# A change to a kernel

A Trainium2 kernel in Tile for eight cores. Each change is traced through the code before it is run; then its result is given, and at the end why.

## The inputs

From the reference program:

~~~python
kernel_name = 'mk_adaln_d1_jaxref_r8_351b4a'
~~~

The reference program's inputs, by name, type and shape, before any split over the cores:

~~~text
L0_attn_x: bfloat16 [4, 512, 128]
L0_attn_Wq: bfloat16 [128, 128]
L0_attn_bq: bfloat16 [128]
L0_attn_Wk: bfloat16 [128, 128]
L0_attn_bk: bfloat16 [128]
L0_attn_Wv: bfloat16 [128, 128]
L0_attn_bv: bfloat16 [128]
L0_attn_Wo: bfloat16 [128, 128]
L0_attn_bo: bfloat16 [128]
L0_attn_Wrf: bfloat16 [1, 16, 8, 64]
L0_ffn_Wqkv: bfloat16 [6, 128, 3072]
L0_ffn_q_scale: bfloat16 [6, 64]
L0_ffn_k_scale: bfloat16 [6, 64]
L0_ffn_Wo: bfloat16 [6, 1024, 128]
L0_ffn_ln_g: bfloat16 [6, 128]
L0_ffn_ln_b: bfloat16 [6, 128]
L0_ffn_W1: bfloat16 [6, 128, 682]
L0_ffn_b1: bfloat16 [6, 682]
L0_ffn_W2: bfloat16 [6, 341, 128]
L0_ffn_b2: bfloat16 [6, 128]
L0_c: bfloat16 [4, 128]
L0_wmod: bfloat16 [128, 768]
~~~

## The kernel

This version passes the check below. Parts that the changes do not touch are left out, as marked.

~~~python
import ml_dtypes
import numpy as np
import concourse.bass as bass
import concourse.tile as tile
from concourse import mybir
F32 = mybir.dt.float32
BF16 = mybir.dt.bfloat16
ALU = mybir.AluOpType
ACT = mybir.ActivationFunctionType
L = 6
H = 16
T = 256
HB = 34
W = T + HB
NK = T + 33
EPS_LN = 1e-5
INNER = 341
RG = [list(range(8))]
def input_shard_spec():
    return {}
def _tables():
    f = np.arange(32)
# ... lines 23 to 25 left out
    def tab(t, sign):
        t = np.asarray(t, np.float64)
        ang = t[None, :] * inv[:, None]
        s = sc[:, None] ** (sign * (t - 111.0)[None, :] / 16.0)
        r = np.stack([np.cos(ang) * s, -np.sin(ang) * s, np.sin(ang) * s], 1)
        return np.tile(r, (4, 1, 1))
# ... lines 32 to 34 left out
def _masks():
    m = np.zeros((2, 32, 128), np.float32)
    i = np.arange(32)[:, None]
    a = np.arange(64)[None, :]
    m[:, :, 0:64] = np.where((a >= i) & (a <= i + 32), 0.0, -1e30)
    m[0, 0, 64:96] = -1e30
    return np.tile(m, (1, 4, 1))
# ... lines 42 to 45 left out
    def tab(t, sign):
        t = np.asarray(t, np.float64)[:, None]
        s = sc[None, :] ** (sign * (t - 48.0) / 16.0)
        return np.stack([np.cos(t * inv) * s, np.sin(t * inv) * s], 1)
# ... lines 50 to 73 left out
    for cc in range(8):
# ... lines 75 to 88 left out
def kernel(tc, ins, outs):
# ... lines 90 to 93 left out
    with es:
        cp = es.enter_context(tc.tile_pool(name="cp", bufs=1))
        e2 = contextlib.ExitStack()
        wk = e2.enter_context(tc.tile_pool(name="wk", bufs=2))
        wk3 = e2.enter_context(tc.tile_pool(name="wk3", bufs=3))
        ps = e2.enter_context(tc.tile_pool(name="ps", bufs=1, space=bass.MemoryType.PSUM))
        def bankA():
            return ps.tile([128, 512], F32, name="bankA", bufs=2)
        def bankM():
            return ps.tile([128, 512], F32, name="bankM", bufs=2)
        bS = ps.tile([128, 2, 512], F32, name="bS")
        bO = ps.tile([128, 2, 512], F32, name="bO")
        V = nc.vector
        class _Act:
            def __init__(self):
                self.pre = None
                self.seen = []
            def _dep(self, inst, to):
                tc.add_manual_dep(inst.ins, to.ins.name, mybir.DependencyInfo(mybir.DependencyClass.NoSync, mybir.DependencyReason.DATA), reason="function set order")
            def load(self, name):
                p = nc.scalar.preload_act_table_set(name)
                for i in self.seen:
                    self._dep(p, i)
                self.pre, self.seen = p, []
            def _run(self, i, func=None):
                if func in (ACT.Square, ACT.Identity, ACT.Copy):
                    return i
                if self.pre is not None:
                    self._dep(i, self.pre)
                self.seen.append(i)
                return i
            def activation(self, **kw):
                return self._run(nc.scalar.activation(**kw), kw["func"])
            def copy(self, **kw):
                return self._run(nc.scalar.copy(**kw), ACT.Copy)
        S = _Act()
        G = nc.gpsimd
        MM = nc.tensor.matmul
        pid = nc.partition_id()
        half = pid % 2
        slot = (pid // 2) * 2
        x4 = cp.tile([128, 4, 128], BF16, name="x4")
# ... lines 136 to 140 left out
        cbf = cp.tile([128, cn.shape[1]], BF16, name="cbf")
        nc.scalar.dma_start(out=cbf[:], in_=cdram[:, :])
        def C(n):
            o, w = co[n]
            return cbf[:, o:o + w]
        ident = C("ident")
        b32 = C("b32")
        den = C("den")
        ti, te = C("ti"), C("te")
        hmask = C("hmask").rearrange("p (g m) -> p g m", g=8)
        def load(name, shape, ap, eng=None):
            t = cp.tile(shape, BF16, name=name)
            (eng or nc.sync).dma_start(out=t[:], in_=ap)
            return t
        cvec = load("cvec", [128, 1], ins["L0_c"][bass.ds(pid // 2, 1), :].rearrange("o p -> p o"), nc.gpsimd)
        wmod = load("wmod", [128, 768], ins["L0_wmod"][:, :], nc.scalar)
        wa = cp.tile([128, 4, 128], BF16, name="wa")
# ... lines 158 to 160 left out
        rows4 = cp.tile([4, 128], BF16, name="rows4")
        for j, n in enumerate(("bq", "bk", "bv", "bo")):
            nc.sync.dma_start(out=rows4[j:j + 1, :], in_=ins["L0_attn_" + n].rearrange("(o p) -> o p", o=1))
        bvrow = load("bvrow", [1, 128], ins["L0_attn_bv"].rearrange("(o p) -> o p", o=1))
        md = nc.inline_tensor(_masks().astype(ml_dtypes.bfloat16))
        mask = cp.tile([128, 128], BF16, name="mask")
        nc.gpsimd.dma_start(out=mask[:], in_=md[bass.ds(half, 1), :, :].rearrange("o p q -> p (o q)"))
        fl = np.zeros((2, 128, 1), np.float32)
        fl[1] = 1.0
        fd = nc.inline_tensor(fl)
        flag = cp.tile([128, 1], F32, name="flag")
        nc.gpsimd.dma_start(out=flag[:], in_=fd[bass.ds(half, 1), :, :].rearrange("o p q -> p (o q)"))
        r6 = cp.tile([6, 128 * 3 + 682], BF16, name="r6")
        o = 0
        ro = {}
        for n, w in (("ln_g", 128), ("ln_b", 128), ("b2", 128), ("b1", 682)):
            nc.sync.dma_start(out=r6[:, o:o + w], in_=ins["L0_ffn_" + n][:, :])
            ro[n] = o
            o += w
        qs6 = cp.tile([6, 2, 64], BF16, name="qs6")
        for qk, n in enumerate(("q_scale", "k_scale")):
            nc.sync.dma_start(out=qs6[:, qk, :], in_=ins["L0_ffn_" + n][:, :])
        td = nc.inline_tensor(_tables())
        tabf = cp.tile([128, 6 * 256 + 3 * 37], F32, name="tabf")
        wqkv = cp.tile([128, L, 3072], BF16, name="wqkv")
        wo = cp.tile([128, L, 8, 128], BF16, name="wo")
        w1 = cp.tile([128, L, 682], BF16, name="w1")
        w2 = cp.tile([128, L, 3, 128], BF16, name="w2")
        for l in range(L):
            nc.sync.dma_start(out=wqkv[:, l, :], in_=ins["L0_ffn_Wqkv"][l])
            if l == 0:
                nc.sync.dma_start(out=tabf[:], in_=td[:, :])
            nc.sync.dma_start(out=w1[:, l, :], in_=ins["L0_ffn_W1"][l])
            nc.sync.dma_start(out=wo[:, l], in_=ins["L0_ffn_Wo"][l].rearrange("(c r) d -> r c d", r=128))
            nc.sync.dma_start(out=w2[:, l, 0:2, :], in_=ins["L0_ffn_W2"][l, 0:256].rearrange("(c r) d -> r c d", r=128))
            nc.sync.dma_start(out=w2[0:85, l, 2, :], in_=ins["L0_ffn_W2"][l, 256:341])
        tab = tabf[:, 0:1536].rearrange("p (a b) -> p a b", a=6)
        tabh = tabf[:, 1536:].rearrange("p (a b) -> p a b", a=3)
        Vz = [cp.tile([128, 4, 1024], BF16, name="Vz0")]
        epsc = cp.tile([128, 1], F32, name="epsc")
        V.memset(epsc[:], EPS_LN)
        tiny = cp.tile([128, 1], F32, name="tiny")
        V.memset(tiny[:], 2.0 ** -64)
        SET = "natural_log_exp_and_others"
        S.load(SET)
        def modulation(cvec, T_, mps):
            c0 = T_([128, 1], F32, "mc0")
            V.tensor_scalar(out=c0[:], in0=cvec[:], scalar1=-80.0, scalar2=None, op0=ALU.max)
            th = T_([128, 1], F32, "th")
            nc.scalar.activation(out=th[:], in_=c0[:], func=ACT.Exp, scale=-1.0)
            th1 = T_([128, 1], F32, "th1")
            V.tensor_scalar(out=th1[:], in0=th[:], scalar1=1.0, scalar2=None, op0=ALU.add)
            th2 = T_([128, 1], F32, "th2")
            V.reciprocal(out=th2[:], in_=th1[:])
            sc_ = T_([128, 1], BF16, "sc_")
            V.tensor_tensor(out=sc_[:], in0=th2[:], in1=cvec[:], op=ALU.mult)
            for j in range(6):
                MM(mps[:, j:j + 1], lhsT=wmod[:, j * 128:(j + 1) * 128], rhs=sc_[:], start=True, stop=True)
            mod = T_([128, 6], F32, "mod")
            V.tensor_copy(out=mod[:], in_=mps[:, 0:6])
            modp = T_([128, 6], F32, "modp")
            V.tensor_scalar(out=modp[:], in0=mod[:], scalar1=1.0, scalar2=None, op0=ALU.add)
            gsg = T_([128, 6], F32, "gsg")
            V.tensor_scalar(out=gsg[:], in0=mod[:], scalar1=0.0, scalar2=2.0, op0=ALU.is_ge, op1=ALU.mult)
            gab = T_([128, 6], F32, "gab")
            V.scalar_tensor_tensor(out=gab[:], in0=mod[:], scalar=-1.0, in1=mod[:], op0=ALU.mult, op1=ALU.max)
            V.tensor_scalar(out=gab[:], in0=gab[:], scalar1=0.25, scalar2=None, op0=ALU.max)
            gg = T_([128, 6], F32, "gg")
            V.scalar_tensor_tensor(out=gg[:], in0=gsg[:], scalar=-1.0, in1=gab[:], op0=ALU.add, op1=ALU.mult)
            return mod, modp, gg
        mod, modp, gg = modulation(cvec, lambda sh, dt, n: cp.tile(sh, dt, name=n), bankA())
        sa, ca, ga = mod[:, 0:1], modp[:, 1:2], gg[:, 2:3]
        sb, cb, gb = mod[:, 3:4], modp[:, 4:5], gg[:, 5:6]
        hT = cp.tile([128, 512], BF16, name="hT")
        xT = cp.tile([128, W], F32, name="xT")
        ph = bankA()
        px = bankA()
        mv = cp.tile([128, 4, V.BN_AGGR_DIM], F32, name="mv")
        lg = cp.tile([128, 4], F32, name="lg")
        rs = cp.tile([128, 4], F32, name="rs")
        for j in range(4):
            sn = wk.tile([128, V.BN_STATS_DIM], F32, name="sn")
            V.bn_stats(out=sn[:], in_=x4[:, j, :])
            V.bn_aggr(out=mv[:, j, :], in_=sn[:])
        S.activation(out=lg[:], in_=mv[:, :, 1], func=ACT.Ln, bias=epsc[:])
        S.activation(out=rs[:], in_=lg[:], func=ACT.Exp, scale=-0.5)
        for j in range(4):
            xn = wk.tile([128, 128], BF16, name="xn")
            V.tensor_scalar(out=xn[:], in0=x4[:, j, :], scalar1=mv[:, j, 0:1], scalar2=rs[:, j:j + 1], op0=ALU.subtract, op1=ALU.mult)
            MM(ph[:, j * 128:(j + 1) * 128], lhsT=xn[:], rhs=ident, start=True, stop=True)
            MM(px[:, j * 128:(j + 1) * 128], lhsT=x4[:, j, :], rhs=ident, start=True, stop=True)
        S.activation(out=hT[:], in_=ph[:], func=ACT.Identity, scale=ca, bias=sa)
        wps = bankA()
        for j in range(4):
            MM(wps[:, j * 128:(j + 1) * 128], lhsT=wa[:, j, :], rhs=ident, start=True, stop=True)
        wT = cp.tile([128, 4, 128], BF16, name="wT")
        V.tensor_copy(out=wT[:], in_=wps[:].rearrange("p (a b) -> p a b", a=4))
        aps_ = bankM()
        MM(aps_[:, 0:4], lhsT=rows4[:], rhs=ident[0:4, 0:4], start=True, stop=True)
        veca = cp.tile([128, 4], F32, name="veca")
        V.tensor_copy(out=veca[:], in_=aps_[:, 0:4])
        onesr = cp.tile([1, 128], BF16, name="onesr")
        V.memset(onesr[:], 1.0)
        MM(aps_[:, 128:256], lhsT=onesr[:], rhs=bvrow[:], start=True, stop=True)
        bvr = cp.tile([128, 128], F32, name="bvr")
        V.tensor_copy(out=bvr[:], in_=aps_[:, 128:256])
        gbo = cp.tile([128, 1], F32, name="gbo")
        V.tensor_tensor(out=gbo[:], in0=veca[:, 3:4], in1=ga, op=ALU.mult)
        V.tensor_scalar(out=xT[:], in0=px[:, 222:512], scalar1=gbo[:], scalar2=None, op0=ALU.add)
        big = wk.tile([128, 8192], BF16, name="big", bufs=1)
        wbd = big[:, 4096:5120].rearrange("p (a b) -> p a b", a=16)
        bmask = C("bmask")
        V.tensor_tensor(out=wbd, in0=wrf[:].unsqueeze(1).to_broadcast([128, 16, 64]),
                        in1=bmask.unsqueeze(2).to_broadcast([128, 16, 64]), op=ALU.mult)
        wbf = big[:, 4096:5120]
        kps = bankA()
        MM(kps[:], lhsT=wT[:, 1, :], rhs=hT[:], start=True, stop=True)
        kT = cp.tile([128, 512], BF16, name="kT")
        V.tensor_scalar(out=kT[:], in0=kps[:], scalar1=veca[:, 1:2], scalar2=None, op0=ALU.add)
        ksq = cp.tile([128, 512], BF16, name="ksq")
        S.activation(out=ksq[:], in_=kps[:], func=ACT.Square, bias=veca[:, 1:2])
        eps_ = bankM()
        for j in range(4):
            MM(eps_[:, j * 16:(j + 1) * 16], lhsT=ksq[:, j * 128:(j + 1) * 128], rhs=bmask, start=True, stop=True)
        va = cp.tile([128, 4, 144], BF16, name="va")
        S.activation(out=va[:, :, 128:144], in_=eps_[:, 0:64].rearrange("p (a b) -> p a b", a=4), func=ACT.Exp, scale=-0.5)
        vp = bankA()
        for j in range(4):
            MM(vp[:, j * 128:(j + 1) * 128], lhsT=hT[:, j * 128:(j + 1) * 128], rhs=wT[:, 2, :], start=True, stop=True)
        vt = cp.tile([128, 4, 128], BF16, name="vt")
        V.tensor_tensor(out=vt[:], in0=vp[:].rearrange("p (a b) -> p a b", a=4), in1=bvr[:].unsqueeze(1).to_broadcast([128, 4, 128]), op=ALU.add)
        V.tensor_tensor(out=va[:, :, 0:128].rearrange("p a (h d) -> p a h d", h=16), in0=vt[:].rearrange("p a (h d) -> p a h d", h=16),
                        in1=va[:, :, 128:144].unsqueeze(3).to_broadcast([128, 4, 16, 8]), op=ALU.mult)
        alpha = big[:, 0:4096].rearrange("p (a b) -> p a b", a=4)
        for j in range(4):
            for hh in range(2):
                lp = bankM()
                MM(lp[:], lhsT=kT[:, j * 128:(j + 1) * 128], rhs=wbf[:, hh * 512:(hh + 1) * 512], start=True, stop=True)
                S.activation(out=alpha[:, j, hh * 512:(hh + 1) * 512], in_=lp[:], func=ACT.Exp)
        qps = bankA()
        MM(qps[:, 0:W], lhsT=wT[:, 0, :], rhs=hT[:, 222:512], start=True, stop=True)
        qT = cp.tile([128, W], BF16, name="qT")
        V.tensor_scalar(out=qT[:], in0=qps[:, 0:W], scalar1=veca[:, 0:1], scalar2=None, op0=ALU.add)
        vps = bankA()
        col = 0
        place = {}
# ... lines 307 to 310 left out
        CH = [(0, 128), (128, 128), (256, 85)]
# ... lines 312 to 317 left out
        vec = cp.tile([128, col], F32, name="vec")
        b1c = place["b1", 0, 0]
        V.tensor_copy(out=vec[:, 0:b1c], in_=vps[:, 0:b1c])
        lnb16 = cp.tile([128, 6], BF16, name="lnb16")
        V.tensor_copy(out=lnb16[:], in_=vps[:, place["ln_b"]:place["ln_b"] + 6])
        def b1v(t):
            return t[:, b1c:b1c + 36].rearrange("p (a c l) -> p a c l", a=2, c=3)
# ... lines 325 to 327 left out
        qr6 = cp.tile([6, 2, 2, 4, 32], BF16, name="qr6")
# ... lines 329 to 334 left out
        scal = cp.tile([128, L, 2, 2], F32, name="scal")
        V.tensor_copy(out=scal[:], in_=sps[:, 0:24].rearrange("p (k x l) -> p l k x", k=2, x=2))
        def vcol(key, l):
            return vec[:, place[key] + l: place[key] + l + 1]
        D = cp.tile([128, 8], F32, name="D")
        Db = cp.tile([128, 8], BF16, name="Db")
        nbd = big[:, 6144:7168].rearrange("p (a b) -> p a b", a=8)
        dbd = big[:, 7168:8192].rearrange("p (a b) -> p a b", a=8)
        phi = wk.tile([128, 8, W], BF16, name="phi", tag="KR")
# ... lines 344 to 354 left out
        V.tensor_copy(out=Db[:], in_=D[:])
# ... lines 356 to 364 left out
        rza = cp.tile([128, 1], F32, name="rza")
        V.reciprocal(out=rza[:], in_=za[:, 0:1])
        zfs = cp.tile([128, W], F32, name="zfs")
        V.tensor_scalar(out=rza[:], in0=rza[:], scalar1=2.0 ** -24, scalar2=None, op0=ALU.mult)
        V.tensor_scalar(out=zfs[:], in0=zf[:, 0:W], scalar1=1e-6 * 2.0 ** -24, scalar2=None, op0=ALU.mult)
        V.scalar_tensor_tensor(out=zfs[:], in0=dn[:, 0:W], scalar=rza[:], in1=zfs[:], op0=ALU.mult, op1=ALU.add)
        S.activation(out=zfs[:], in_=zfs[:], func=ACT.Ln)
        rdn = cp.tile([128, W], F32, name="rdn")
        S.activation(out=rdn[:], in_=zfs[:], func=ACT.Exp, scale=-1.0)
        ctx = cp.tile([128, W], BF16, name="ctx")
        V.scalar_tensor_tensor(out=ctx[:], in0=nm[:, 0:W], scalar=rza[:], in1=rdn[:], op0=ALU.mult, op1=ALU.mult)
        op_ = bankA()
        MM(op_[:, 0:W], lhsT=wT[:, 3, :], rhs=ctx[:], start=True, stop=True)
        AXX = mybir.AxisListType.X
        def chk_a():
            w2s = cp.tile([128, 64], BF16, name="w2s")
# ... lines 381 to 383 left out
            mxs = cp.tile([128, 3], F32, name="mxs")
            V.memset(mxs[:], 0.0)
            V.tensor_reduce(out=mxs[:, 0:1], in_=va[:, :, 128:144], axis=mybir.AxisListType.XY, op=ALU.min)
            V.tensor_reduce(out=mxs[0:64, 1:2], in_=wn[0:64, 0:16], axis=AXX, op=ALU.max)
            V.tensor_reduce(out=mxs[:, 2:3], in_=zfc[:], axis=AXX, op=ALU.max, apply_absolute_value=True)
            ok = cp.tile([128, 1], F32, name="ok")
            V.tensor_scalar(out=ok[:], in0=mxs[:, 0:1], scalar1=9e-27, scalar2=None, op0=ALU.is_ge)
            V.scalar_tensor_tensor(out=ok[:], in0=mxs[:, 1:2], scalar=53.0, in1=ok[:], op0=ALU.is_le, op1=ALU.mult)
            V.scalar_tensor_tensor(out=ok[:], in0=mxs[:, 2:3], scalar=42.6, in1=ok[:], op0=ALU.is_le, op1=ALU.mult)
            V.scalar_tensor_tensor(out=ok[:], in0=zac[:], scalar=1e9, in1=ok[:], op0=ALU.is_le, op1=ALU.mult)
            V.scalar_tensor_tensor(out=ok[:], in0=zac[:], scalar=1e-9, in1=ok[:], op0=ALU.is_ge, op1=ALU.mult)
            return ok
        zfc = cp.tile([128, W], F32, name="zfc")
        S.activation(out=zfc[:], in_=zf[:, 0:W], func=ACT.Ln, scale=2.0 ** -24)
        zac = cp.tile([128, 1], F32, name="zac")
        V.tensor_copy(out=zac[:], in_=za[:, 0:1])
        x1b = cp.tile([128, W], BF16, name="x1b")
        V.scalar_tensor_tensor(out=x1b[:], in0=op_[:, 0:W], scalar=ga, in1=xT[:], op0=ALU.mult, op1=ALU.add)
        x1 = cp.tile([128, W], F32, name="x1")
        V.scalar_tensor_tensor(out=x1[:], in0=op_[:, 0:W], scalar=ga, in1=xT[:], op0=ALU.mult, op1=ALU.add)
        def lnorm(src, src_bf, n, out_fn):
            cps = bankM()
            MM(cps[:, 0:n], lhsT=C("cen"), rhs=src_bf, start=True, stop=True)
            mp = cps if n <= 256 else bankA()
            MM(mp[:, 512 - n:512], lhsT=C("mean"), rhs=src_bf, start=True, stop=True)
            sq = wk.tile([128, W], BF16, name="sqln")
            S.activation(out=sq[:, 0:n], in_=cps[:, 0:n], func=ACT.Square)
            xc = wk.tile([128, W], F32, name="xc", bufs=1)
            V.tensor_tensor(out=xc[:, 0:n], in0=src, in1=mp[:, 512 - n:512], op=ALU.subtract)
            MM(cps[:, 0:n], lhsT=C("mean"), rhs=sq[:, 0:n], start=True, stop=True)
            S.activation(out=cps[:, 0:n], in_=cps[:, 0:n], func=ACT.Ln, bias=epsc[:])
            rstd = wk.tile([128, W], F32, name="rstd", bufs=1)
            S.activation(out=rstd[:, 0:n], in_=cps[:, 0:n], func=ACT.Exp, scale=-0.5)
            out_fn(xc[:, 0:n], rstd[:, 0:n])
        ysh = cp.tile([128, T + 1], F32, name="ysh")
        ysb = wk.tile([128, W], BF16, name="ysb")
        V.memset(ysh[0:64, T:T + 1], 0.0)
        V.memset(ysb[0:64, W - 1:W], 0.0)
        sbf = cp.tile([128, 1], F32, name="sbf")
        V.tensor_tensor(out=sbf[:], in0=flag[:], in1=sb, op=ALU.mult)
        def fin0(xc, rstd):
            t_ = wk.tile([128, W], F32, name="t_", bufs=1)
            V.scalar_tensor_tensor(out=t_[:], in0=xc, scalar=cb, in1=rstd, op0=ALU.mult, op1=ALU.mult)
            V.tensor_scalar(out=ysb[0:64, 33:W - 1], in0=t_[0:64, HB:W], scalar1=sb[0:64], scalar2=None, op0=ALU.add)
            V.tensor_scalar(out=ysb[64:128, HB:W], in0=t_[64:128, HB:W], scalar1=sb[64:128], scalar2=None, op0=ALU.add)
            V.tensor_scalar(out=t_[:, 0:HB], in0=t_[:, 0:HB], scalar1=flag[:], scalar2=sbf[:], op0=ALU.mult, op1=ALU.add)
            G.tensor_copy(out=ysb[0:64, 0:33], in_=t_[0:64, 1:HB])
            G.tensor_copy(out=ysb[64:128, 0:HB], in_=t_[64:128, 0:HB])
            S.activation(out=ysh[0:64, 0:T], in_=t_[0:64, HB:W], func=ACT.Identity, bias=sb[0:64])
            S.activation(out=ysh[64:128, 1:T + 1], in_=t_[64:128, HB:W], func=ACT.Identity, bias=sb[64:128])
        lnorm(x1[:], x1b[:], W, fin0)
        b1f = cp.tile([128, 36], F32, name="b1f")
        def b1prep(l):
            bp = bankM()
            for part in range(2):
                for ci, (c0, cw) in enumerate(CH):
                    k = part * 3 + ci
                    MM(bp[0:cw, k:k + 1], lhsT=w1[:, l, part * INNER + c0: part * INNER + c0 + cw], rhs=lnb16[:, l:l + 1], start=True, stop=True)
            bo_ = b1f[:, l * 6:l * 6 + 6].rearrange("p (a c) -> p a c", a=2)
            bi_ = bp[:, 0:6].rearrange("p (a c) -> p a c", a=2)
            V.tensor_tensor(out=bo_[:, :, 0:2], in0=bi_[:, :, 0:2], in1=b1v(vec)[:, :, 0:2, l], op=ALU.add)
            V.tensor_tensor(out=bo_[0:85, :, 2], in0=bi_[0:85, :, 2], in1=b1v(vec)[0:85, :, 2, l], op=ALU.add)
        GSET = "gelu_and_others"
        Vz.append(cp.tile([128, 4, 1024], BF16, name="Vz1"))
        st = [dict() for _ in range(L + 1)]
        st[0]["ysb"] = ysb
        x1g = cp.tile([128, T], F32, name="x1g")
        gb2 = cp.tile([128, 1], F32, name="gb2")
        xo = cp.tile([128, T], BF16, name="xo")
        mine = [cp.tile([128, 264], BF16, name="mine0"), cp.tile([128, 128], BF16, name="mine1")]
        every = [None, None]
        def finish(c, fin):
            t0, n = FC[c]
            V.scalar_tensor_tensor(out=xo[:, t0:t0 + n], in0=fin, scalar=gb, in1=x1g[:, t0:t0 + n], op0=ALU.mult, op1=ALU.add)
            tp = bankM()
            m = mine[c]
            if c == 0:
                MM(tp[:, 0:128], lhsT=xo[:, 0:128], rhs=ident, start=True, stop=True)
                MM(tp[0:1, 128:256], lhsT=xo[:, 128:129], rhs=ident, start=True, stop=True)
                V.tensor_copy(out=m[:, 0:128], in_=tp[:, 0:128])
                V.tensor_copy(out=m[0:1, 128:256], in_=tp[0:1, 128:256])
            else:
                MM(tp[0:127, 0:128], lhsT=xo[:, 129:256], rhs=ident, start=True, stop=True)
                V.tensor_copy(out=m[0:127, :], in_=tp[0:127, 0:128])
            w = 264 - 136 * c
            ev = wk.tile([128, 8, w], BF16, name="ev", tag="KR")
            every[c] = ev
            with tc.collective(replica_groups=RG, shared_outs=[ev[:]], sems=1) as cc:
                (recv,) = cc.sems
                inc = cc.remote_dma_broadcast_einops(ev[:], m[:], remote_sem=recv, repeat="R p f -> S p R f")
                cc.wait_inc(recv, inc, acquire=[ev[:]])
            od = out.rearrange("b s d -> (b s) d").rearrange("(r t) d -> t r d", r=8)
            if c == 0:
                nc.sync.dma_start(out=od[0:128], in_=ev[:, :, 0:128])
                nc.scalar.dma_start(out=od[128:129], in_=ev[0:1, :, 128:256])
            else:
                nc.sync.dma_start(out=od[129:256], in_=ev[0:127])
        def prep(l):
            E = V if l == 0 else G
            wp = wk.tile([128, 2, 4, 2, 128], BF16, name="wp")
            tl = wk.tile([128, 2, 4, 256], BF16, name="tl")
            th_ = wk.tile([128, 4, 37], BF16, name="th_")
            for qk in (1, 0):
                for X in range(2):
                    E.tensor_copy(out=wp[:, qk, :, X, :].rearrange("p g (h f) -> p g h f", h=4),
                                  in_=wqkv[:, l, qk * 1024:(qk + 1) * 1024].rearrange("p (g h x f) -> p g h x f", g=4, h=4, x=2)[:, :, :, X, :])
            for qk in (1, 0):
                sX = scal[:, l, qk, :].unsqueeze(2)
                sR = scal[:, l, qk, ::-1].unsqueeze(2)
                G.tensor_tensor(out=tl[:, qk, 0:2, :], in0=tab[:, qk * 3:qk * 3 + 1, :].to_broadcast([128, 2, 256]), in1=sX.to_broadcast([128, 2, 256]), op=ALU.mult)
                G.tensor_tensor(out=tl[:, qk, 2:4, :], in0=tab[:, qk * 3 + 1:qk * 3 + 3, :], in1=sR.to_broadcast([128, 2, 256]), op=ALU.mult)
                h0, hn = (0, 35) if qk else (35, 2)
                G.tensor_tensor(out=th_[:, 0:2, h0:h0 + hn], in0=tabh[:, 0:1, h0:h0 + hn].to_broadcast([128, 2, hn]), in1=sX.to_broadcast([128, 2, hn]), op=ALU.mult)
                G.tensor_tensor(out=th_[:, 2:4, h0:h0 + hn], in0=tabh[:, 1:3, h0:h0 + hn], in1=sR.to_broadcast([128, 2, hn]), op=ALU.mult)
            d = st[l]
            d["wp"], d["tl"], d["th"] = wp, tl, th_
            d["KR"] = wk.tile([128, 4, 2, NK], BF16, name="KR", tag="KR")
            d["QR"] = wk.tile([128, 4, 2, T], BF16, name="QR")
        TC = [(2, 128), (130, 126)]
        FC = [(0, 129), (129, 127)]
        def QK(l, c, gp, qk):
            d = st[l]
            t0, n = TC[c]
            pa = bankA()
            pv = pa[:].rearrange("p (x t) -> p x t", x=2)[:, :, 0:2 * n]
            for gi in range(2):
                for X in range(2):
                    MM(pv[:, X, gi * n:(gi + 1) * n], lhsT=d["wp"][:, qk, gp * 2 + gi, X, :], rhs=d["ysb"][:, 33 + t0:33 + t0 + n], start=True, stop=True)
            raw = wk3.tile([128, 2, 256], BF16, name="raw")
            S.copy(out=raw[:, :, 0:2 * n], in_=pv)
            sq = wk3.tile([128, 2, 256], BF16, name="sq")
            V.tensor_tensor(out=sq[:, :, 0:2 * n], in0=raw[:, :, 0:2 * n], in1=raw[:, :, 0:2 * n], op=ALU.mult)
            nps = bankM()
            nv = nps[:, 0:2 * n]
            for X in range(2):
                MM(nv, lhsT=b32, rhs=sq[:, X, 0:2 * n], start=(X == 0), stop=(X == 1))
            S.activation(out=nv, in_=nv, func=ACT.Ln, scale=2.0 ** 24, bias=tiny[:])
            rr = wk3.tile([128, 256], BF16, name="rr")
            S.activation(out=rr[:, 0:2 * n], in_=nv, func=ACT.Exp, scale=-0.5)
            V.tensor_scalar(out=rr[:, 0:2 * n], in0=rr[:, 0:2 * n], scalar1=1e12 * 2.0 ** -12, scalar2=None, op0=ALU.min)
            p1 = wk3.tile([128, 2, 256], BF16, name="p1")
            p2 = wk3.tile([128, 2, 256], BF16, name="p2")
            def v4(t):
                return t[:, :, 0:2 * n].rearrange("p x (g t) -> p x g t", g=2)
            dst = d["KR"][:, gp * 2:gp * 2 + 2, :, 33 + t0:33 + t0 + n] if qk else d["QR"][:, gp * 2:gp * 2 + 2, :, t0:t0 + n]
            tb = d["tl"][:, qk, :, t0:t0 + n]
            (G if qk else V).tensor_tensor(out=v4(p1), in0=v4(raw), in1=tb[:, 0:2, :].unsqueeze(2).to_broadcast([128, 2, 2, n]), op=ALU.mult)
            V.tensor_tensor(out=v4(p2), in0=v4(raw[:, ::-1, :]), in1=tb[:, 2:4, :].unsqueeze(2).to_broadcast([128, 2, 2, n]), op=ALU.mult)
            V.tensor_tensor(out=p2[:, :, 0:2 * n], in0=p1[:, :, 0:2 * n], in1=p2[:, :, 0:2 * n], op=ALU.add)
            V.tensor_tensor(out=dst.rearrange("p g x t -> p x g t"), in0=v4(p2),
                            in1=rr[:, 0:2 * n].rearrange("p (g t) -> p g t", g=2).unsqueeze(1).to_broadcast([128, 2, 2, n]), op=ALU.mult)
        def VV(l, b, hh, eng):
            pv = bankA()
            for par in range(2):
                k0 = 1 + 32 * (2 * b + par)
                MM(pv[par * 64:par * 64 + 64, :], lhsT=st[l]["ysb"][:, k0:k0 + 64], rhs=wqkv[:, l, 2048 + hh * 512:2048 + (hh + 1) * 512],
                   start=True, stop=True, tile_position=(0, par * 64))
            dst = Vz[l % 2][:, b, hh * 512:(hh + 1) * 512]
            if eng:
                V.tensor_copy(out=dst, in_=pv[:])
            else:
                S.copy(out=dst, in_=pv[:])
        def HL(l):
            d = st[l]
            yb = d["ysb"]
            ph_ = bankA()
            for c in range(8):
                MM(ph_[:, c * 37:c * 37 + 35], lhsT=d["wp"][:, 1, c // 2, c % 2, :], rhs=yb[:, 0:35], start=True, stop=True)
                MM(ph_[:, c * 37 + 35:c * 37 + 37], lhsT=d["wp"][:, 0, c // 2, c % 2, :], rhs=yb[:, 33:35], start=True, stop=True)
            pv = ph_[:, 0:296].rearrange("p (g x t) -> p g x t", g=4, x=2)
            sqh = wk.tile([128, 4, 2, 37], BF16, name="sqh")
# ... lines 555 to 559 left out
            lnh = wk.tile([128, 4, 37], F32, name="lnh")
            S.activation(out=lnh[:], in_=nv, func=ACT.Ln, scale=2.0 ** 24, bias=tiny[:])
            rh = wk.tile([128, 4, 37], BF16, name="rh")
            S.activation(out=rh[:], in_=lnh[:], func=ACT.Exp, scale=-0.5)
            kh = wk.tile([128, 4, 2, 37], BF16, name="kh")
            for X in range(2):
                V.scalar_tensor_tensor(out=kh[:, :, X, :], in0=rh[:], scalar=1e12 * 2.0 ** -12, in1=pv[:, :, X, :], op0=ALU.min, op1=ALU.mult)
            h1 = wk.tile([128, 4, 2, 37], BF16, name="h1")
            h2 = wk.tile([128, 4, 2, 37], BF16, name="h2")
            V.tensor_tensor(out=h1[:], in0=kh[:], in1=d["th"][:, 0:2, :].unsqueeze(1).to_broadcast([128, 4, 2, 37]), op=ALU.mult)
            V.tensor_tensor(out=h2[:], in0=kh[:, :, ::-1, :], in1=d["th"][:, 2:4, :].unsqueeze(1).to_broadcast([128, 4, 2, 37]), op=ALU.mult)
            V.tensor_tensor(out=d["KR"][:, :, :, 0:35], in0=h1[:, :, :, 0:35], in1=h2[:, :, :, 0:35], op=ALU.add)
            V.tensor_tensor(out=d["QR"][:, :, :, 0:2], in0=h1[:, :, :, 35:37], in1=h2[:, :, :, 35:37], op=ALU.add)
        def AS(l, c, gp, pr):
# ... lines 574 to 576 left out
            for par in range(2):
                for e in range(2):
# ... lines 579 to 581 left out
                    if last is not None:
                        tc.add_manual_dep(m_.ins, last.ins.name, mybir.DependencyInfo(mybir.DependencyClass.NoSync, mybir.DependencyReason.DATA), reason="bank flags")
            if c == 0:
                for e in range(2):
                    r = slice((2 * pr + e) * 32, (2 * pr + e) * 32 + 32)
                    MM(bS[0:64, e, h0:h0 + 128], lhsT=mask[r, 64:128], rhs=te[r, :], start=False, stop=False, skip_group_check=True, tile_position=((2 * pr + e) * 32, 0))
            for gi in range(2):
                for j in range(2):
                    for X in range(2):
                        for par in range(2):
                            for e in range(2):
# ... lines 593 to 595 left out
                                o_ = h0 + gi * 64 + j * 32
                                m_ = MM(bS[par * 64:par * 64 + 64, e, o_:o_ + 32], lhsT=d["KR"][r, gp * 2 + gi, X, 1 + t0:65 + t0],
                                        rhs=d["QR"][r, gp * 2 + gi, X, t0:32 + t0], start=False, stop=(X == 1), skip_group_check=True, tile_position=(hp * 32, par * 64))
            st[0]["lastS"] = m_
            pt = wk3.tile([128, 2, 128], BF16, name="pt")
            S.activation(out=pt[:], in_=bS[:, :, h0:h0 + 128], func=ACT.Exp, scale=8.0)
            d["pt", c, gp, pr] = pt
        def AR(l, c, gp, pr):
            d = st[l]
            pt = d["pt", c, gp, pr]
            if gp == 0 and pr == 0:
                d["on", c] = wk.tile([128, 2, 4, 128], BF16, name="on")
            h0 = pr * 256
            for par in range(2):
                for e in range(2):
                    MM(bO[e * 64:e * 64 + 64, par, h0 + 128:h0 + 256], lhsT=den[par * 64:par * 64 + 64, 0:64], rhs=pt[par * 64:par * 64 + 64, e, :],
                       start=True, stop=True, tile_position=(par * 64, e * 64))
            for gi in range(2):
                for j in range(2):
                    for par in range(2):
                        for e in range(2):
                            hd = (gp * 2 + gi) * 4 + pr * 2 + e
                            o_ = gi * 64 + j * 32
                            MM(bO[e * 64:e * 64 + 64, par, h0 + o_:h0 + o_ + 32], lhsT=Vz[l % 2][par * 64:par * 64 + 64, 2 * c + j, hd * 64:hd * 64 + 64],
                               rhs=pt[par * 64:par * 64 + 64, e, o_:o_ + 32], start=True, stop=True, tile_position=(par * 64, e * 64))
            dn_ = bO[:, :, h0 + 128:h0 + 256]
            u = l * 8 + c * 4 + gp * 2 + pr
            for e in range(2):
                m_ = MM(bS[:, e, 128 + 2 * u:130 + 2 * u], lhsT=pt[:, e, :], rhs=C("sel"), start=True, stop=True, skip_group_check=True)
                tc.add_manual_dep(m_.ins, st[0]["lastS"].ins.name, mybir.DependencyInfo(mybir.DependencyClass.NoSync, mybir.DependencyReason.DATA), reason="bank flags")
            st[0]["lastS"] = m_
            S.activation(out=dn_, in_=dn_, func=ACT.Ln)
            rd = wk.tile([128, 2, 128], BF16, name="rd")
            S.activation(out=rd[:], in_=dn_, func=ACT.Exp, scale=-1.0)
            V.tensor_tensor(out=d["on", c][:, pr, gp * 2:gp * 2 + 2, :].rearrange("p g (j r t) -> p r (g j) t", j=2, r=2),
                            in0=bO[:, :, h0:h0 + 128].rearrange("p r (g t) -> p r g t", g=4),
                            in1=rd[:].rearrange("p r (g t) -> p r g t", g=4), op=ALU.mult)
        def FFa(l, c):
# ... lines 634 to 636 left out
            on = d["on", c]
            ap_ = bankM()
            for k in range(8):
                MM(ap_[:, 0:n], lhsT=wo[:, l, k, :], rhs=on[:, k % 2, k // 2, :], start=(k == 0), stop=(k == 7))
# ... lines 641 to 643 left out
            if c == 1:
                mx = wk.tile([128, 16], BF16, name="mx")
                G.memset(mx[:], 0.0)
                G.tensor_copy(out=mx[64:128, 0:1], in_=ysh[64:128, 256:257])
                mr = wk.tile([128, 8, 16], BF16, name="mr")
                with tc.collective(replica_groups=RG, shared_outs=[mr[:]], sems=1) as cc:
                    (recv,) = cc.sems
                    inc = cc.remote_dma_broadcast_einops(mr[:], mx[:], remote_sem=recv, repeat="R p f -> S p R f")
                    cc.wait_inc(recv, inc, acquire=[mr[:]])
                G.tensor_scalar(out=ysh[64:128, 0:1], in0=mr[64:128, bass.ds(slot, 1), 0:1].rearrange("p o f -> p (o f)"), scalar1=flag[64:128], scalar2=None, op0=ALU.mult)
            f0, fn = FC[c]
            y2 = wk.tile([128, 129], BF16, name="y2")
            V.tensor_copy(out=y2[:, 0:fn], in_=ysh[:, f0:f0 + fn])
            if l == L - 1 and c == 0:
                mm = wk.tile([128, 2], F32, name="mm")
                dall = bS[:, :, 128:128 + 16 * L]
                V.tensor_reduce(out=mm[:, 0:1], in_=dall, axis=mybir.AxisListType.XY, op=ALU.max)
                V.tensor_reduce(out=mm[:, 1:2], in_=dall, axis=mybir.AxisListType.XY, op=ALU.min)
                V.scalar_tensor_tensor(out=okA[:], in0=mm[:, 0:1], scalar=2.0 ** 60, in1=okA[:], op0=ALU.is_le, op1=ALU.mult)
                V.scalar_tensor_tensor(out=okA[:], in0=mm[:, 1:2], scalar=2.0 ** -60, in1=okA[:], op0=ALU.is_ge, op1=ALU.mult)
                V.tensor_scalar(out=mine[0][:, 256:257], in0=okA[:], scalar1=-1.0, scalar2=1.0, op0=ALU.mult, op1=ALU.add)
            if l == L - 1:
                tl_ = slice(f0, f0 + fn)
                V.scalar_tensor_tensor(out=x1g[0:64, tl_], in0=ysh[0:64, tl_], scalar=gb[0:64], in1=x1g[0:64, tl_], op0=ALU.mult, op1=ALU.add)
                V.scalar_tensor_tensor(out=x1g[64:128, tl_], in0=ysh[64:128, f0 + 1:f0 + fn + 1], scalar=gb[64:128], in1=x1g[64:128, tl_], op0=ALU.mult, op1=ALU.add)
            xh = wk.tile([128, 129], BF16, name="xhf")
            d["xh", c] = xh
            def fin1(xc, rstd):
                V.scalar_tensor_tensor(out=xh[:, 0:fn], in0=xc, scalar=vcol("ln_g", l), in1=rstd, op0=ALU.mult, op1=ALU.mult)
            lnorm(ysh[:, f0:f0 + fn], y2[:, 0:fn], fn, fin1)
        def FFb(l, c):
            d = st[l]
            t0, n = FC[c]
            xh = d["xh", c]
            S.load(GSET)
            pg = bankA()
            pa = bankA()
            for ci, (c0, cw) in enumerate(CH):
                MM(pg[0:cw, ci * n:(ci + 1) * n], lhsT=w1[:, l, INNER + c0:INNER + c0 + cw], rhs=xh[:, 0:n], start=True, stop=True)
            for ci, (c0, cw) in enumerate(CH):
                MM(pa[0:cw, ci * n:(ci + 1) * n], lhsT=w1[:, l, c0:c0 + cw], rhs=xh[:, 0:n], start=True, stop=True)
            ags = []
            for ci, (c0, cw) in enumerate(CH):
                ge = wk3.tile([128, 129], F32, name="ge")
                S.activation(out=ge[0:cw, 0:n], in_=pg[0:cw, ci * n:(ci + 1) * n], func=ACT.Gelu, bias=b1f[0:cw, l * 6 + 3 + ci:l * 6 + 4 + ci])
                ag = wk3.tile([128, 129], BF16, name="ag")
                V.scalar_tensor_tensor(out=ag[0:cw, 0:n], in0=pa[0:cw, ci * n:(ci + 1) * n], scalar=b1f[0:cw, l * 6 + ci:l * 6 + 1 + ci], in1=ge[0:cw, 0:n], op0=ALU.add, op1=ALU.mult)
                ags.append(ag)
            fin = bankM()[:, 0:n]
            for ci, (c0, cw) in enumerate(CH):
                MM(fin, lhsT=w2[0:cw, l, ci, :], rhs=ags[ci][0:cw, 0:n], start=(ci == 0), stop=(ci == 2))
            if l < L - 1 or c == 1:
                S.load(SET)
            if l == L - 1:
                finish(c, fin)
                return
            b2c = vcol("b2", l)
            V.scalar_tensor_tensor(out=ysh[64:128, t0 + 1:t0 + n + 1], in0=fin[64:128, :], scalar=b2c[64:128], in1=ysh[64:128, t0 + 1:t0 + n + 1], op0=ALU.add, op1=ALU.add)
            V.scalar_tensor_tensor(out=ysh[0:64, t0:t0 + n], in0=fin[0:64, :], scalar=b2c[0:64], in1=ysh[0:64, t0:t0 + n], op0=ALU.add, op1=ALU.add)
            if c == 1:
                st[l + 1]["ysb"] = wk.tile([128, W], BF16, name="ysb")
            yb = st[l + 1]["ysb"]
            if c == 0:
                V.tensor_copy(out=yb[:, 34:163], in_=ysh[:, 1:130])
                G.tensor_copy(out=yb[0:64, 33:34], in_=ysh[0:64, 0:1])
            else:
                V.tensor_copy(out=yb[:, 163:290], in_=ysh[:, 130:257])
                hr = wk.tile([128, 8, 34], BF16, name="hr")
                d["hr"] = hr
                with tc.collective(replica_groups=RG, shared_outs=[hr[:]], sems=1) as cc:
                    (recv,) = cc.sems
                    inc = cc.remote_dma_broadcast_einops(hr[:], yb[:, 256:290], remote_sem=recv, repeat="R p f -> S p R f")
                    cc.wait_inc(recv, inc, acquire=[hr[:]])
                hsl = hr[:, bass.ds(slot, 1), :].rearrange("p o f -> p (o f)")
                G.tensor_scalar(out=yb[:, 0:33], in0=hsl[:, 0:33], scalar1=flag[:], scalar2=None, op0=ALU.mult)
                G.tensor_scalar(out=yb[64:128, 33:34], in0=hsl[64:128, 33:34], scalar1=flag[64:128], scalar2=None, op0=ALU.mult)
        prep(0)
        V.tensor_tensor(out=gb2[:], in0=gb, in1=vcol("b2", L - 1), op=ALU.mult)
        G.tensor_scalar(out=x1g[:], in0=x1[:, HB:W], scalar1=gb2[:], scalar2=None, op0=ALU.add)
        G.memset(mine[0][:], 0.0)
        G.memset(mine[1][:], 0.0)
        for qk in (1, 0):
            QK(0, 1, 0, qk)
        QK(0, 1, 1, 1)
        QK(0, 1, 1, 0)
        VV(0, 3, 0, 0)
        VV(0, 3, 1, 1)
        for l in range(L):
            nx = l + 1 < L
            QK(l, 0, 0, 1)
            QK(l, 0, 0, 0)
            VV(l, 2, 0, 0)
            VV(l, 2, 1, 0)
# ... lines 737 to 760 left out
            if l == 0:
                okA = chk_a()
            if nx:
                prep(l + 1)
# ... lines 765 to 769 left out
                QK(l + 1, 1, 0, 1)
            FFa(l, 0)
            if nx:
                QK(l + 1, 1, 0, 0)
                QK(l + 1, 1, 1, 1)
            FFb(l, 0)
            if nx:
                QK(l + 1, 1, 1, 0)
            if nx:
                VV(l + 1, 3, 0, 0)
                VV(l + 1, 3, 1, 1)
        bps = bankM()
        MM(bps[0:1, 0:8], lhsT=C("den")[:, 0:1], rhs=every[0][:, :, 256], start=True, stop=True)
        nbad = cp.tile([1, 1], mybir.dt.int32, name="nbad")
        with nc.allow_low_precision("a count"):
            V.tensor_reduce(out=nbad[:], in_=bps[0:1, 0:8], axis=AXX, op=ALU.add)
        rv = nc.values_load(nbad[0:1, 0:1], min_val=0, max_val=1024)
        def fallback():
            fp = fs.enter_context(tc.tile_pool(name="fp", bufs=1))
            pf = fs.enter_context(tc.tile_pool(name="pf", bufs=1, space=bass.MemoryType.PSUM))
            A = nc.scalar
            XY = mybir.AxisListType.XY
            cnt = [0]
            def P():
                return pf.tile([128, 512], F32, name="fA", bufs=4)
            def P2():
                return pf.tile([128, 2, 512], F32, name="fB", bufs=2)
            def F(shape, dt=F32, name=None):
                cnt[0] += 1
                return fp.tile(shape, dt, name=name or "f%d" % cnt[0])
            def bc(ap, d, shape):
                return ap.unsqueeze(d).to_broadcast(shape)
# ... lines 802 to 807 left out
            mkd = nc.inline_tensor(mks)
            nc.sync.dma_start(out=ropo[:], in_=tqd[:, :, :])
            nc.sync.dma_start(out=ropp[:], in_=tkd[:, :, :])
            nc.sync.dma_start(out=mkt[:], in_=mkd[:, :, :])
            wbd = F([128, 16, 64], BF16)
            bmask = C("bmask")
# ... lines 814 to 873 left out
            with tc.For_i(0, 4, 1) as b:
# ... lines 875 to 994 left out
                def fin0_(xc, r):
                    V.scalar_tensor_tensor(out=xc[:], in0=xc[:], scalar=fcb, in1=r[:], op0=ALU.mult, op1=ALU.mult)
                    V.tensor_scalar(out=yf[0:64, 0:512], in0=xc[0:64], scalar1=fsb[0:64], scalar2=None, op0=ALU.add)
                    V.tensor_scalar(out=yf[64:128, 1:513], in0=xc[64:128], scalar1=fsb[64:128], scalar2=None, op0=ALU.add)
                    V.tensor_copy(out=yb[:, 32:545], in_=yf[:])
                ln_fm(x1f[:], x1h[:], fin0_)
                with tc.For_i(0, L, 1) as l:
# ... lines 1002 to 1012 left out
                    with tc.For_i(0, 4, 1) as i:
# ... lines 1014 to 1017 left out
                        def proj(cols, n, w0):
                            t = P2()
                            for hh in range(2):
                                MM(t[0:n, hh, :], lhsT=yi[:, cols], rhs=wl[:, w0 + hh * 512:w0 + (hh + 1) * 512], start=True, stop=True)
                            return t
# ... lines 1023 to 1035 left out
                        for c in range(8):
# ... lines 1037 to 1048 left out
                            V.tensor_tensor(out=sm[:], in0=sp[:, :, 0:160], in1=bc(mk[:], 1, [128, 2, 160]), op=ALU.add)
                            V.tensor_reduce(out=mx_[:], in_=sm[:], axis=AXX, op=ALU.max)
                            V.tensor_tensor(out=sm[:], in0=sm[:], in1=bc(mx_[:], 2, [128, 2, 160]), op=ALU.subtract)
                            A.activation(out=sm[:], in_=sm[:], func=ACT.Exp, scale=8.0)
                            V.tensor_reduce(out=mx_[:], in_=sm[:], axis=AXX, op=ALU.add)
                            V.reciprocal(out=mx_[:], in_=mx_[:])
                            pb = F([128, 2, 160], BF16, "fpb")
# ... lines 1056 to 1071 left out
                        for c in range(8):
                            MM(t[:, 0:128], lhsT=wol[:, c, :], rhs=onf[:, c, :], start=(c == 0), stop=(c == 7))
                        V.tensor_tensor(out=yf[0:64, bass.ds(i * 128, 128)], in0=t[0:64, 0:128], in1=yf[0:64, bass.ds(i * 128, 128)], op=ALU.add)
                        V.tensor_tensor(out=yf[64:128, bass.ds(i * 128 + 1, 128)], in0=t[64:128, 0:128], in1=yf[64:128, bass.ds(i * 128 + 1, 128)], op=ALU.add)
                    V.tensor_copy(out=x1h[:], in_=yf[:, 0:512])
                    xhf_ = F([128, 512], BF16, "fxh")
                    def finf(xc, r):
                        V.scalar_tensor_tensor(out=xhf_[:], in0=xc[:], scalar=lv[:, 0:1], in1=r[:], op0=ALU.mult, op1=ALU.mult)
# ... lines 1080 to 1093 left out
                    V.scalar_tensor_tensor(out=yf[0:64, 0:512], in0=t[0:64, :], scalar=lv[0:64, 1:2], in1=yf[0:64, 0:512], op0=ALU.add, op1=ALU.add)
                    V.scalar_tensor_tensor(out=yf[64:128, 1:513], in0=t[64:128, :], scalar=lv[64:128, 1:2], in1=yf[64:128, 1:513], op0=ALU.add, op1=ALU.add)
                    V.tensor_copy(out=yb[:, 32:545], in_=yf[:])
                xof = F([128, 512], BF16, "fxo")
                V.scalar_tensor_tensor(out=xof[0:64], in0=yf[0:64, 0:512], scalar=fgb[0:64], in1=x1f[0:64], op0=ALU.mult, op1=ALU.add)
                V.scalar_tensor_tensor(out=xof[64:128], in0=yf[64:128, 1:513], scalar=fgb[64:128], in1=x1f[64:128], op0=ALU.mult, op1=ALU.add)
                t = P()
                for j in range(4):
                    MM(t[:, j * 128:(j + 1) * 128], lhsT=xof[:, j * 128:(j + 1) * 128], rhs=ident, start=True, stop=True)
                ot = F([128, 4, 128], BF16, "fot")
                V.tensor_copy(out=ot[:], in_=t[:].rearrange("p (j d) -> p j d", j=4))
                nc.sync.dma_start(out=out[bass.ds(b, 1), :, :].rearrange("o (j p) d -> p (o j) d", p=128), in_=ot[:])
        e2.close()
        with tc.If(rv > 0, preferred_fallthrough_block=False):
            with contextlib.ExitStack() as fs:
                fallback()
~~~

## The check

Each version is built for the chip and then run in the instruction-level simulator with its race detector on. The run must end, and the outputs must be finite and agree with the reference within bounds. A version can fail by a data race, a semaphore race, a deadlock, NaN or inf, wrong values, a read of memory that it has not written, or a refusal by the build. The simulator fills memory that was never written with NaN and refuses most reads of bytes that still belong to an earlier tile. Tile gives a tile its slot at its first write; tiles of one tag take their slots in the order in which the code first writes them, while other ready work may be reordered; a deadlock over slots is found when the kernel is built.

## Change 1, to the kernel above

~~~diff
--- before.py
+++ after.py
@@ -228,9 +228,6 @@
             gg = T_([128, 6], F32, "gg")
             V.scalar_tensor_tensor(out=gg[:], in0=gsg[:], scalar=-1.0, in1=gab[:], op0=ALU.add, op1=ALU.mult)
             return mod, modp, gg
-        mod, modp, gg = modulation(cvec, lambda sh, dt, n: cp.tile(sh, dt, name=n), bankA())
-        sa, ca, ga = mod[:, 0:1], modp[:, 1:2], gg[:, 2:3]
-        sb, cb, gb = mod[:, 3:4], modp[:, 4:5], gg[:, 5:6]
         hT = cp.tile([128, 512], BF16, name="hT")
         xT = cp.tile([128, W], F32, name="xT")
         ph = bankA()
@@ -249,6 +246,9 @@
             V.tensor_scalar(out=xn[:], in0=x4[:, j, :], scalar1=mv[:, j, 0:1], scalar2=rs[:, j:j + 1], op0=ALU.subtract, op1=ALU.mult)
             MM(ph[:, j * 128:(j + 1) * 128], lhsT=xn[:], rhs=ident, start=True, stop=True)
             MM(px[:, j * 128:(j + 1) * 128], lhsT=x4[:, j, :], rhs=ident, start=True, stop=True)
+        mod, modp, gg = modulation(cvec, lambda sh, dt, n: cp.tile(sh, dt, name=n), bankM())
+        sa, ca, ga = mod[:, 0:1], modp[:, 1:2], gg[:, 2:3]
+        sb, cb, gb = mod[:, 3:4], modp[:, 4:5], gg[:, 5:6]
         S.activation(out=hT[:], in_=ph[:], func=ACT.Identity, scale=ca, bias=sa)
         wps = bankA()
         for j in range(4):
@@ -450,7 +450,7 @@
         x1g = cp.tile([128, T], F32, name="x1g")
         gb2 = cp.tile([128, 1], F32, name="gb2")
         xo = cp.tile([128, T], BF16, name="xo")
-        mine = [cp.tile([128, 264], BF16, name="mine0"), cp.tile([128, 128], BF16, name="mine1")]
+        mine = [cp.tile([128, 256], BF16, name="mine0"), cp.tile([128, 128], BF16, name="mine1")]
         every = [None, None]
         def finish(c, fin):
             t0, n = FC[c]
@@ -465,18 +465,18 @@
             else:
                 MM(tp[0:127, 0:128], lhsT=xo[:, 129:256], rhs=ident, start=True, stop=True)
                 V.tensor_copy(out=m[0:127, :], in_=tp[0:127, 0:128])
-            w = 264 - 136 * c
-            ev = wk.tile([128, 8, w], BF16, name="ev", tag="KR")
+            w = 256 - 128 * c
+            if c == 1:
+                ev = wk.tile([128, 8, w], BF16, name="ev", tag="KR")[:]
+            else:
+                ev = Vz[L % 2][:].rearrange("p a (b d) -> p (a b) d", d=256)[:, 0:8, :]
             every[c] = ev
-            with tc.collective(replica_groups=RG, shared_outs=[ev[:]], sems=1) as cc:
+            with tc.collective(replica_groups=RG, shared_outs=[ev], sems=1) as cc:
                 (recv,) = cc.sems
-                inc = cc.remote_dma_broadcast_einops(ev[:], m[:], remote_sem=recv, repeat="R p f -> S p R f")
-                cc.wait_inc(recv, inc, acquire=[ev[:]])
+                inc = cc.remote_dma_broadcast_einops(ev, m[:], remote_sem=recv, repeat="R p f -> S p R f")
+                cc.wait_inc(recv, inc, acquire=[ev])
             od = out.rearrange("b s d -> (b s) d").rearrange("(r t) d -> t r d", r=8)
-            if c == 0:
-                nc.sync.dma_start(out=od[0:128], in_=ev[:, :, 0:128])
-                nc.scalar.dma_start(out=od[128:129], in_=ev[0:1, :, 128:256])
-            else:
+            if c == 1:
                 nc.sync.dma_start(out=od[129:256], in_=ev[0:127])
         def prep(l):
             E = V if l == 0 else G
@@ -654,14 +654,6 @@
             f0, fn = FC[c]
             y2 = wk.tile([128, 129], BF16, name="y2")
             V.tensor_copy(out=y2[:, 0:fn], in_=ysh[:, f0:f0 + fn])
-            if l == L - 1 and c == 0:
-                mm = wk.tile([128, 2], F32, name="mm")
-                dall = bS[:, :, 128:128 + 16 * L]
-                V.tensor_reduce(out=mm[:, 0:1], in_=dall, axis=mybir.AxisListType.XY, op=ALU.max)
-                V.tensor_reduce(out=mm[:, 1:2], in_=dall, axis=mybir.AxisListType.XY, op=ALU.min)
-                V.scalar_tensor_tensor(out=okA[:], in0=mm[:, 0:1], scalar=2.0 ** 60, in1=okA[:], op0=ALU.is_le, op1=ALU.mult)
-                V.scalar_tensor_tensor(out=okA[:], in0=mm[:, 1:2], scalar=2.0 ** -60, in1=okA[:], op0=ALU.is_ge, op1=ALU.mult)
-                V.tensor_scalar(out=mine[0][:, 256:257], in0=okA[:], scalar1=-1.0, scalar2=1.0, op0=ALU.mult, op1=ALU.add)
             if l == L - 1:
                 tl_ = slice(f0, f0 + fn)
                 V.scalar_tensor_tensor(out=x1g[0:64, tl_], in0=ysh[0:64, tl_], scalar=gb[0:64], in1=x1g[0:64, tl_], op0=ALU.mult, op1=ALU.add)
@@ -671,6 +663,20 @@
             def fin1(xc, rstd):
                 V.scalar_tensor_tensor(out=xh[:, 0:fn], in0=xc, scalar=vcol("ln_g", l), in1=rstd, op0=ALU.mult, op1=ALU.mult)
             lnorm(ysh[:, f0:f0 + fn], y2[:, 0:fn], fn, fin1)
+            if l == L - 1:
+                mm = wk.tile([128, 2], F32, name="mm")
+                d0, d1 = (0, 16 * L - 16) if c == 1 else (16 * L - 16, 16 * L)
+                dall = bS[:, :, 128 + d0:128 + d1]
+                V.tensor_reduce(out=mm[:, 0:1], in_=dall, axis=mybir.AxisListType.XY, op=ALU.max)
+                V.tensor_reduce(out=mm[:, 1:2], in_=dall, axis=mybir.AxisListType.XY, op=ALU.min)
+                V.scalar_tensor_tensor(out=okA[:], in0=mm[:, 0:1], scalar=2.0 ** 60, in1=okA[:], op0=ALU.is_le, op1=ALU.mult)
+                V.scalar_tensor_tensor(out=okA[:], in0=mm[:, 1:2], scalar=2.0 ** -60, in1=okA[:], op0=ALU.is_ge, op1=ALU.mult)
+                if c == 0:
+                    V.tensor_scalar(out=fmine[:, 0:1], in0=okA[:], scalar1=-1.0, scalar2=1.0, op0=ALU.mult, op1=ALU.add)
+                    with tc.collective(replica_groups=RG, shared_outs=[fall[:]], sems=1) as cc:
+                        (recv,) = cc.sems
+                        inc = cc.remote_dma_broadcast_einops(fall[:], fmine[:], remote_sem=recv, repeat="R p f -> S p R f")
+                        cc.wait_inc(recv, inc, acquire=[fall[:]])
         def FFb(l, c):
             d = st[l]
             t0, n = FC[c]
@@ -721,6 +727,9 @@
         V.tensor_tensor(out=gb2[:], in0=gb, in1=vcol("b2", L - 1), op=ALU.mult)
         G.tensor_scalar(out=x1g[:], in0=x1[:, HB:W], scalar1=gb2[:], scalar2=None, op0=ALU.add)
         G.memset(mine[0][:], 0.0)
+        fmine = cp.tile([128, 16], BF16, name="fmine")
+        fall = cp.tile([128, 8, 16], BF16, name="fall")
+        G.memset(fmine[:], 0.0)
         G.memset(mine[1][:], 0.0)
         for qk in (1, 0):
             QK(0, 1, 0, qk)
@@ -779,7 +788,7 @@
                 VV(l + 1, 3, 0, 0)
                 VV(l + 1, 3, 1, 1)
         bps = bankM()
-        MM(bps[0:1, 0:8], lhsT=C("den")[:, 0:1], rhs=every[0][:, :, 256], start=True, stop=True)
+        MM(bps[0:1, 0:8], lhsT=C("den")[:, 0:1], rhs=fall[:, :, 0], start=True, stop=True)
         nbad = cp.tile([1, 1], mybir.dt.int32, name="nbad")
         with nc.allow_low_precision("a count"):
             V.tensor_reduce(out=nbad[:], in_=bps[0:1, 0:8], axis=AXX, op=ALU.add)
@@ -1103,7 +1112,14 @@
                 ot = F([128, 4, 128], BF16, "fot")
                 V.tensor_copy(out=ot[:], in_=t[:].rearrange("p (j d) -> p j d", j=4))
                 nc.sync.dma_start(out=out[bass.ds(b, 1), :, :].rearrange("o (j p) d -> p (o j) d", p=128), in_=ot[:])
+                o4 = ot[:].rearrange("p (a x) d -> p a x d", x=2)
+                ev = every[0]
+                V.tensor_copy(out=ev[:, bass.ds(b * 2, 2), 0:128], in_=o4[:, :, 0, :])
+                V.tensor_copy(out=ev[0:1, bass.ds(b * 2, 2), 128:256], in_=o4[0:1, :, 1, :])
         e2.close()
         with tc.If(rv > 0, preferred_fallthrough_block=False):
             with contextlib.ExitStack() as fs:
                 fallback()
+        od = out.rearrange("b s d -> (b s) d").rearrange("(r t) d -> t r d", r=8)
+        nc.sync.dma_start(out=od[0:128], in_=every[0][:, :, 0:128])
+        nc.scalar.dma_start(out=od[128:129], in_=every[0][0:1, :, 128:256])
~~~

### Trace

1. Hunks in order.
 a. The call of `modulation` moves from before `hT` to after the `ph`/`px` loop. Its PSUM operand goes from `bankA()` to `bankM()`.
 b. `mine0` shrinks from 264 to 256 columns.
 c. In `finish`, for c == 0, `ev` becomes a view of `Vz[L % 2]`. The c == 1 tile keeps tag "KR" with w = 128. The two c == 0 output DMAs leave.
 d. The `mm`/`okA` block leaves its old place in `FFa`.
 e. It returns after `lnorm`, split by c over columns of `bS`, with a new collective from `fmine` into `fall`.
 f. `fmine` and `fall` are created in `cp`, and `fmine` is cleared.
 g. `bps` takes `fall[:, :, 0]` as its moving operand.
 h. The fallback copies `ot` into `every[0]` with a dynamic index.
 i. After the `If`, two DMAs write rows 0 to 128 of each group.

2. Hunk a, names. Does anything between the old and new place read `sa`, `ca`, `ga`, `sb`, `cb` or `gb`? The lines between are the tiles `hT`, `xT`, `mv`, `lg`, `rs`, the statistics, `Ln`, `Exp`, `xn` and the matmuls with `ident`. None uses them; the first reader is `S.activation(out=hT[:], ... scale=ca, bias=sa)`, directly after the new call.

3. Hunk a, slots. bankA with two slots is now first written in the order ph, px, wps, kps. wps needs one slot back: ph is freed by the `hT` activation, which waits on `mod`/`modp`, which wait on the six matmuls into bankM. No bankA is needed for that. kps then needs px or wps back: wps is freed by the `wT` copy, px by the `xT` line, whose `gbo` needs `veca` from `aps_` (bankM, second slot) and `ga`. bankM order is mps, aps_, eps_; mps is freed by the copy into `mod`. No wait points backwards.

4. Hunk a, table set. The `th` Exp is issued by `nc.scalar.activation`, outside `S.seen`. Can it slip past the later load of the gelu set? `S.load(GSET)` gets edges from the activations in `seen`, among them the `lnorm` Ln and Exp on `x1`, which descends from `hT` and so from `th`. The Exp therefore precedes that load. Ln and Exp share one set, so its new neighbours `lg` and `rs` need no switch.

5. Hunks b and c, shapes. `Vz[0]` is [128, 4, 1024]. "p a (b d) -> p (a b) d" with d = 256 gives [128, 16, 256], and 0:8 takes the first 2048 elements of the row. `m[:]` is [128, 256], so "R p f -> S p R f" fills [128, 8, 256]. Writes into `m` are columns 0:128 and, on row 0, 128:256; `G.memset(mine[0][:], 0.0)` covers the rest. For c == 1, w = 256 - 128 = 128 matches `mine1`. `ev` is now an AP in both arms, and each use fits.

6. Hunk c, live data. Does a peer overwrite `Vz[0]` while this core still reads it? `VV` writes and `AR` reads `Vz[l % 2]`. At l = 5 that is `Vz[1]`. `Vz[0]` was last read by AR(4, ...), all emitted before FFa(4, 0), which consumes `on`. `VV(l + 1, ...)` for l = 5 is under `if nx`, so nothing refills it. The collective names the view in `shared_outs=[ev]`, and the peers wait for its ready signal, which as an access to `Vz[0]` follows those reads. `Vz` lives in `cp`, so `e2.close()` does not take it away.

7. Hunk c, tag KR. The order phi, KR(0) to KR(5), ev for c == 1 stays, with one tile fewer at the end. Its size is set by phi, 8 * 290 * 2 = 4640 bytes, so the slot size is unchanged. New `cp` bytes are 32 for `fmine` and 256 for `fall`, less a little from `mine0`: small growth.

8. Hunks d and e, columns. AR writes `128 + 2 * u` with u = l*8 + c*4 + gp*2 + pr. For l = 0 to 4, u runs 0 to 39, columns 128 to 207; l = 5 gives u 40 to 47, columns 208 to 223. At c == 1 the read is 128 to 128 + 80 = 208; at c == 0 it is 208 to 224. The first part was complete after layer 4. The second is complete because FFa(5, 0) reads `on` for c = 0, so all AR(5, 0) were emitted, and c = 1 came before. All 128 partitions are written, since `pt[:, e, :]` has 128 columns.

9. Hunk e, bank. The c == 1 read shares the `bS` banks with the layer 5 scores still being made. The Trainium skill's PSUM page states that two engines on one bank and quadrant at once raise a collision, so only an ordering helps. Tile serialises accesses of two engines to one bank within a tensor, and `bS` is one tile. A VectorE read leaves the has_written bits alone, and a start on the bank clears bits, not data, so the stored columns stay. Each reduce takes one PSUM input, which VectorE allows. Dependencies run in program order, so no cycle arises with the NoSync edges.

10. Hunks e and f, names. `okA` is bound at l == 0 in the loop, before either read at l = 5. `fmine` and `fall` are bound before the loop and found by closure. `fmine` is cleared on all 16 columns before column 0 is written, and the broadcast fills all of `fall`. Its shapes equal those of the `mx`/`mr` exchange. `cc.wait_inc(recv, inc, acquire=[fall[:]])` stands before the reader.

11. Hunk g. `fall[:, :, 0]` is [128, 8] with step 16 in bf16; K = 128, M = 1, N = 8. The sum counts 128 per failing core as before, at most 1024.

12. Hunk h. Row b*512 + j*128 + p of `out` is group r = 2b + j // 2, t = (j % 2)*128 + p. The x = 0 half goes to `ev[:, 2b + a, 0:128]`, t = p. Row 0 of x = 1 is t = 128 and goes to columns 128:256. At b = 0 the groups are 0 and 1; at b = 1, 2 and 3; at b = 3, 6 and 7, inside 8. Both operands are bf16 in SBUF, starting at partition 0.

13. Hunk i. Do the late DMAs spoil a fallback result? They write rows 0 to 128 from `every[0]`, which step 12 refreshed with the same values; rows 129 to 255 keep the fallback's DMA. If the branch is not taken, `every[0]` holds the exchanged data. The collective's wait, the branch writes and the two DMAs are accesses of one `cp` tile, ordered by Tile; the DRAM overlap is with an earlier write of the same tensor. No removed wait is left uncovered.

14. Weighing. No certain or possible fault survived. The riskiest new access is the peers' write into `Vz[0]`; `shared_outs=[ev]` together with `Vz[l % 2]` being `Vz[1]` in the last layer closes it. Next is the write of an outer tile inside the `If`, which relies on Tile's tracking across the block. The forecast is a pass.

Verdict before the run: it passes the check (chance of passing: 82 in 100).

### Result

The version passed the check.

## Why change 1 passed

A near version deadlocked:

~~~text
concourse.bass_interp.DeadlockException: Deadlock detected!
Tile mx_3025 (needed by I-3026, InstMemset from kernel.py::646) is waiting for a slot of tag 'mx' (without tag= or offset=, a tile's tag is its name) of pool 'wk' (bufs=2); all of that tag's slots are held by mx_1171, mx_2106.
Tile bankA_233 (needed by I-244, InstMatmult from kernel.py::218) is waiting for a slot of tag 'bankA' (without tag= or offset=, a tile's tag is its name) of pool 'ps' (bufs=2); all of that tag's slots are held by bankA_198, bankA_199.
[cut]
~~~

From that version to this one:

~~~diff
--- before.py
+++ after.py
@@ -247,5 +247,5 @@
             MM(ph[:, j * 128:(j + 1) * 128], lhsT=xn[:], rhs=ident, start=True, stop=True)
             MM(px[:, j * 128:(j + 1) * 128], lhsT=x4[:, j, :], rhs=ident, start=True, stop=True)
-        mod, modp, gg = modulation(cvec, lambda sh, dt, n: cp.tile(sh, dt, name=n), bankA())
+        mod, modp, gg = modulation(cvec, lambda sh, dt, n: cp.tile(sh, dt, name=n), bankM())
         sa, ca, ga = mod[:, 0:1], modp[:, 1:2], gg[:, 2:3]
         sb, cb, gb = mod[:, 3:4], modp[:, 4:5], gg[:, 5:6]
@@ -666,5 +666,5 @@
             if l == L - 1:
                 mm = wk.tile([128, 2], F32, name="mm")
-                d0, d1 = (0, 16 * L - 8) if c == 1 else (16 * L - 16, 16 * L)
+                d0, d1 = (0, 16 * L - 16) if c == 1 else (16 * L - 16, 16 * L)
                 dall = bS[:, :, 128 + d0:128 + d1]
                 V.tensor_reduce(out=mm[:, 0:1], in_=dall, axis=mybir.AxisListType.XY, op=ALU.max)
~~~

The place most open to breakage is the moved `modulation` call, which needs a PSUM tile while `ph` and `px` are both live. bankA has two slots. `ph` is freed only by `S.activation(out=hT[:], in_=ph[:], ... scale=ca, bias=sa)`, which needs `mod` and `modp`. `px` is freed only by the `xT` line, which needs `gbo`, made from `ga`. The line that keeps it right passes `bankM()`: its first slot is free there, and the copy into `mod` releases it.

The near version passed `bankA()`. Its message shows just that: bankA_233, needed by a matmul, waits while bankA_198 and bankA_199 hold both slots: by program order `ph` and `px`, the only two `bankA()` calls printed before it. The six modulation matmuls then wait for slots whose release waits on their own result. The rule, a slot taken at first write and a slot cycle found at build, is the checker's; the message agrees in naming the tile's writing instruction as the one that waits for the slot.

The message also lists mx_3025 waiting on tag mx; likely this follows from the same stall, since the diff does not touch that tag.

The other differing line, `(0, 16 * L - 16)`, stops the c == 1 read at column 208. With `16 * L - 8` it would reach 216, columns of `u` 40 to 43, which AR(5, 0) writes; what that does was not run.

On a chip. No chip run of this version is shown, and a pass in the simulator leaves that open.

The trace in hindsight. Step 3 decided it: it names the two bankA slots, the `hT` and `xT` releases and the bankM tile that breaks the cycle. Step 8 closes the column split: u 0 to 39 gives columns 128 to 207, u 40 to 47 gives 208 to 223, so a read of 128 to 208 is complete. Its order of c = 1 before c = 0 rests partly on left-out lines of the layer loop. Step 12's index map and step 7's 4640 bytes recount correctly. Step 6 leans on the ready signal for peers; the pass settles that for the checker only. Step 13's doubt about the branch write and the late DMAs is settled likewise only if the run took the branch, which is not shown. Step 11 is inexact: `okA` is [128, 1], one flag for each partition, so a failing core adds up to 128 and not always 128; the bound of 1024 and the test `rv > 0` are unaffected.

To carry over. When a call that takes a PSUM tile moves between the writes of other tiles and their readers, count the tag's slots at the new place and check whether any holder's release needs the moved call's result.
